# A change to a kernel

A Trainium2 kernel in raw Bass. Each change is traced through the code before it is run; then its result is given, and at the end why.

## The reference

~~~python
import numpy as np
import jax
import jax.numpy as jnp
def _softmax(x, axis=-1):
    return jax.nn.softmax(x, axis=axis)
def _gelu(x):
    return jax.nn.gelu(x, approximate=True)
def _silu(x):
    return jax.nn.silu(x)
def _sigmoid(x):
    return jax.nn.sigmoid(x)
def _layernorm(x, axis=-1, eps=1e-05):
    m = jnp.mean(x, axis=axis, keepdims=True)
    v = jnp.var(x, axis=axis, keepdims=True)
    return (x - m) / jnp.sqrt(v + eps)
def _scatter_add(tgt, idx, src, axis=0):
    return tgt.at[idx].add(src)
def _segment_sum(src, seg, n):
    return jax.ops.segment_sum(src, seg, n)
kernel_name = 'mk_adj_preln_d1_adj_r2_953be4'
def setup_inputs(seed: int=0):
    np.random.seed(seed)
    _w = jnp.asarray
    def _rec_inputs():
        import jax
        import jax.numpy as jnp
        _gk = jax.random.key(seed)
        x = -0.0005207 + 1.001 * jax.random.normal(jax.random.fold_in(_gk, 1), (8192, 128), jnp.float32)
        _a = jax.random.bernoulli(jax.random.fold_in(_gk, 2), 0.00195312, (8192, 8192))
        adj = _a.astype(jnp.int32)
        return (x, adj)
    x, adj = _rec_inputs()
    def _L0_gnn_setup():
        import jax, jax.numpy as jnp
        import numpy as np
        ALPHA = 0.2
        key = jax.random.key(seed)
        k1, k2, k3, k4 = jax.random.split(key, 4)
        N, Fin, Fout = (4096, 128, 128)
        h = jax.random.normal(k1, (N, Fin), dtype=jnp.float32)
        adj = jax.random.randint(k2, (N, N), 0, 2, dtype=jnp.int32)
        wlim = np.sqrt(6.0 / (Fin + Fout)).astype(np.float32)
        W = jax.random.uniform(k3, (Fin, Fout), dtype=jnp.float32, minval=-wlim, maxval=wlim)
        alim = np.sqrt(6.0 / (2 * Fout + 1)).astype(np.float32)
        a = jax.random.uniform(k4, (2 * Fout, 1), dtype=jnp.float32, minval=-alim, maxval=alim)
        return {'h': h, 'adj': adj, 'W': W, 'a': a}
    _L0_gnn_all = _L0_gnn_setup()
    _L0_gnn_in = {k: v for k, v in _L0_gnn_all.items() if k in ('W', 'a')}
    del _L0_gnn_all
    return {'x': x, 'adj': adj, 'L0_gnn_W': _L0_gnn_in['W'], 'L0_gnn_a': _L0_gnn_in['a']}
def reference(x, adj, L0_gnn_W, L0_gnn_a):
    import jax
    import jax.numpy as jnp
    def _L0_gnn_ref(h, adj, W, a):
        import jax, jax.numpy as jnp
        import numpy as np
        ALPHA = 0.2
        Fout = W.shape[1]
        Wh = h @ W
        a1, a2 = (a[:Fout, 0], a[Fout:, 0])
        f1 = Wh @ a1
        f2 = Wh @ a2
        e = jax.nn.leaky_relu(f1[:, None] + f2[None, :], negative_slope=ALPHA)
        e = jnp.where(adj == 0, -jnp.inf, e)
        attention = jax.nn.softmax(e, axis=1)
        h_prime = attention @ Wh
        return h_prime
    h = jnp.maximum(_layernorm(x, axis=-1), 0.0)
    x = x + _L0_gnn_ref(h, adj, L0_gnn_W, L0_gnn_a)
    return x
_drawn_inputs = setup_inputs
def setup_inputs(seed=0):
    import zlib
    import numpy as np
    out = dict(_drawn_inputs(seed))
    spreads = {}
    factors = {}
    for name, (base, spread) in spreads.items():
        noise = np.random.default_rng([zlib.crc32(name.encode()), seed]).standard_normal(out[name].shape)
        drawn = base * np.exp(spread * noise) if base else spread * noise
        out[name] = jnp.asarray(drawn.astype(out[name].dtype))
    for name, factor in factors.items():
        out[name] = (out[name] * factor).astype(out[name].dtype)
    return out
~~~

## The kernel

This version passes the check below. Parts that the changes do not touch are left out, as marked.

~~~python
import math
from contextlib import ExitStack
import concourse.bass as bass
from concourse import mybir
ALU = mybir.AluOpType
ACT = mybir.ActivationFunctionType
AX_X = mybir.AxisListType.X
F32 = mybir.dt.float32
# ... lines 9 to 14 stand in the diff
BANK = 512
CHUNK = PACK * BANK
SLOPE = 0.2
EPS = 1e-5
LOW = 2048.0
NEG = 3.0e38
F2_LIMIT = 6.0
WH_LIMITS = (2.0 ** -8, 2.0 ** 6)
SCALE = 256.0
CAP = 32000.0
# ... lines 25 to 30 stand in the diff
    NB = N // P
    NQ = NB // PACK
    NC = N // CHUNK
    KC = CHUNK // BANK
# ... lines 35 to 40 stand in the diff
    BATCHES = [(0, 1), (1, 4), (4, 8), (8, 12), (12, 16)]
    assert D == P and Fo == P and N % CHUNK == 0 and GC == NQ and UN == NQ and BATCHES[-1][1] == NQ
    def batch_of(g):
        return next(k for k, (lo, hi) in enumerate(BATCHES) if lo <= g < hi)
    with ExitStack() as ctx:
        def sb(name, shape, dt):
            return ctx.enter_context(nc.sbuf_tensor(name, shape, dt))
        def ps(name, shape, dt):
            return ctx.enter_context(nc.psum_tensor(name, shape, dt))
        def sem(name):
            return ctx.enter_context(nc.semaphore(name))
        xm = sb("xm", [P, NQ, BANK], F32)
# ... lines 53 to 64 stand in the diff
        a_sb = sb("a_sb", [P, 2], F32)
        cst = sb("cst", [P, 2], F32)
        stats = sb("stats", [P, NB, 6], F32)
        small = sb("small", [P, 7, NB], F32)
        exps = sb("exps", [P, NB, 2], F32)
        packed = sb("packed", [P, NB, 2], F32)
        low = sb("low", [P, 1], F32)
        lim = sb("lim", [P, 3], F32)
# ... lines 73 to 78 stand in the diff
        stage = ps("stage", [P, 4, BANK], F32)
# ... lines 80 to 95 stand in the diff
        out_dram = out.rearrange("(q p s) d -> p q (s d)", p=P, s=PACK)
# ... lines 97 to 111 stand in the diff
            def load_x(k):
                lo, hi = BATCHES[k]
                sp.dma_start(xm[:, lo:hi, :], x_dram[:, lo:hi, :]).then_inc(x_loaded[k], 16)
            for k in range(len(BATCHES)):
                load_x(k)
            with sp.Fori(0, NQ) as q:
                sp.wait_ge(s["rows_done"], (q + 1) * PACK)
                sp.dma_start(out_dram[:, q, :], xm[:, q, :]).then_inc(s["out_stored"], 16)
            sp.wait_ge(s["flag_ready"], 1)
# ... lines 121 to 124 left out
            with sp.Else():
                sp.dma_start(xm[:], x_dram).then_inc(s["x_again"], 16)
                with sp.Fori(0, NQ) as q:
                    sp.wait_ge(s["rows_done"], NB + (q + 1) * PACK)
                    sp.dma_start(out_dram[:, q, :], xm[:, q, :]).then_inc(s["out_stored"], 16)
                sp.wait_ge(s["out_stored"], 16 * 2 * NQ)
# ... lines 131 to 137 stand in the diff
                                    pattern=[[-1, P]], channel_multiplier=1).then_inc(s["ident_ready"], 1)
# ... lines 139 to 153 stand in the diff
                pass
            with pool.Else():
                pool.wait_ge(s["transposed"], NQ * UN)
                for n in range(GC):
                    load(0, n // PACK, n % PACK)
                with pool.Fori(1, NQ) as q:
                    for c in range(NC):
                        for r in range(PACK):
                            pool.wait_ge(s["g_shift"], (q - 1) * GC + c * PACK + r + 1)
                            load(q, c, r)
        @block.tensor
# ... lines 165 to 175 stand in the diff
            def features(g, h):
                if h == 0:
                    pe.wait_ge(s["ht_ready"], g + 1)
                if g == 0 and h == 0:
                    pe.wait_ge(s["wx_ready"], 2)
                else:
                    pe.wait_ge(s["wh_ready"], 2 * g + h)
                for r in range(2):
                    k = (2 * h + r) * P
# ... lines 185 to 212 stand in the diff
                    w, t = (b * PACK + k) % NW, b * PACK + k
                    st, end = b == 0 and k == 0, b == UN - 1 and k == PACK - 1
                    def high():
                        return nc.tensor.matmul(acc[:, r, 0:2 * E1], wtv[:, w, r, 1, :], pairv[:, t, :, 0:E1],
                                                start=st, stop=end)
                    def lower():
                        return nc.tensor.matmul(acc[:, r, 0:E1], wtv[:, w, r, 0, :], pairv[:, t, 0, 0:E1],
                                                start=False, stop=False)
                    if end:
                        lower()
                        mm = high()
                    else:
                        high()
                        mm = lower()
                if b == UN - 1 and r < PACK - 1:
                    mm.then_inc(s["acc_done"], 1)
                if r == PACK - 1:
                    mm.then_inc(s["used"], 1)
            def unit(u, b, q):
                pe.wait_ge(s["weighted"], u * PACK + PACK)
                for r in range(PACK):
                    if b == 0:
                        pe.wait_ge(s["acc_free"], q * PACK - PACK + r + 1)
# ... lines 236 to 238 left out
            nc.tensor.transpose(acc[:, 0, 0:P], wx[:, 0:Fo], ident[:]).then_inc(s["wtp_ready"], 1)
            pe.wait_ge(s["wt_ready"], 1)
            pe.wait_ge(s["a_loaded"], 16)
            nc.tensor.matmul(acc[:, 1, 0:2], wt[:], a_sb[:], start=True, stop=True).then_inc(s["wap_ready"], 1)
            x_transposes(0)
# ... lines 244 to 262 stand in the diff
                pe.wait_ge(s["pair_ready"], b + 1)
                for r in range(PACK):
# ... lines 265 to 286 stand in the diff
            for k in range(3):
                mm = nc.tensor.matmul(stage[0:1, 0, k * P:(k + 1) * P], lim[:, k:k + 1], ident[:],
                                      start=(k == 0), stop=(k == 2), skip_group_check=True)
            mm.then_inc(s["limits_turned"], 1)
            pe.wait_ge(s["flag_ready"], 1)
# ... lines 292 to 294 left out
            with pe.Else():
                pe.wait_ge(s["acc_free"], NB)
# ... lines 297 to 309 stand in the diff
                        pe.wait_ge(s["g_probs"], at + 1)
                        for k in range(KC):
                            for r in range(PACK):
                                mm = nc.tensor.transpose(stage[:, k, r * P:(r + 1) * P], scoreq[:, k, r, :], ident[:])
                            mm.then_inc(s["g_tp"], 1)
                        for k in range(KC):
                            pe.wait_ge(s["g_t"], at * KC + k + 1)
                            for r in range(PACK):
                                mm = nc.tensor.matmul(acc[:, 0, 0:Fo], probt[:, k, r * P:(r + 1) * P],
# ... lines 319 to 321 left out
                        mm.then_inc(s["g_sums"], 1)
        @block.scalar
        def _(act):
            def normalise(g):
                act.wait_ge(s["ln_ready"], batch_of(g) + 1)
                if g >= 2:
                    act.wait_ge(s["xt_ready"], g - 1)
                for r in range(HALF):
                    t = g * PACK + r
                    mm = nc.scalar.activation(xn[:, g % 2, r * P:(r + 1) * P], xm[:, g, r * P:(r + 1) * P],
                                              ACT.Identity, scale=small[:, 5, t:t + 1], bias=small[:, 6, t:t + 1])
                mm.then_inc(s["xn_ready"], 1)
            def relu(g):
                act.wait_ge(s["xt_ready"], g + 1)
                if g >= 2:
                    act.wait_ge(s["whp_ready"], 2 * (g - 1))
                nc.scalar.activation(ht[:, g % 2, :], stage[:, 2, :], ACT.Relu).then_inc(s["ht_ready"], 1)
            def keep(g, h):
                act.wait_ge(s["whp_ready"], 2 * g + h + 1)
                t = g * PACK + 2 * h
                nc.scalar.activation(wh[:, t:t + 2, :],
                                     stage[:, 3, :].rearrange("p (r c) -> p r c", r=2)[:, :, 0:WC], ACT.Copy
                                     ).then_inc(s["wh_ready"], 1)
            def exponentials(g):
                if g == 0:
                    act.wait_ge(s["cst_ready"], 2)
                act.wait_ge(s["wh_ready"], 2 * g + 2)
                if g >= 2:
                    act.wait_ge(s["pair_ready"], g - 1)
                sl = slice(g * PACK, (g + 1) * PACK)
# ... lines 352 to 357 stand in the diff
                    mm = nc.scalar.activation(tmp[:, g % 2, r, 0:Fo], wh[:, g * PACK + r, 0:Fo], ACT.Identity,
                                              scale=tmp[:, g % 2, r, Fo:E1])
                mm.then_inc(s["scaled_ready"], 1)
            def high_part(g):
# ... lines 362 to 371 stand in the diff
                nc.scalar.activation(small[:, 4, sl], small[:, 1, sl], ACT.Ln).then_inc(s["log_ready"], 1)
                act.wait_ge(s["log_ready"], k + 1)
                nc.scalar.activation(small[:, 3, sl], small[:, 4, sl], ACT.Exp, scale=-0.5
                                     ).then_inc(s["root_ready"], 1)
            act.dma_start(wx[:, 0:Fo], W).then_inc(s["w_loaded"], 16)
# ... lines 377 to 380 left out
            nc.scalar.activation(wt[:], acc[:, 0, 0:P], ACT.Copy).then_inc(s["wt_ready"], 1)
            root(0)
            normalise(0)
            relu(0)
            root(1)
            normalise(1)
            keep(0, 0)
            relu(1)
            keep(0, 1)
# ... lines 390 to 396 stand in the diff
            keep(1, 1)
            exponentials(1)
            normalise(3)
# ... lines 400 to 415 stand in the diff
                    normalise(b + 4)
                if b + 2 < NQ:
                    keep(b + 2, 1)
# ... lines 419 to 436 stand in the diff
                pass
            with act.Else():
                act.wait_ge(s["weighted"], NQ * UN * PACK)
                for q in range(NQ):
                    act.wait_ge(s["rowp_ready"], NQ + q + 1)
                    nc.scalar.activation(f2q[:, q], acc[:, q % 4, :].rearrange("p (s k) -> p s k", k=P), ACT.Copy,
                                         scale=-1.0).then_inc(s["row_ready"], 1)
                with act.Fori(0, NQ) as q:
                    for n in range(GC):
# ... lines 446 to 449 left out
                        for k in range(KC):
                            act.wait_ge(s["g_tp"], at * KC + k + 1)
                            nc.scalar.activation(probt[:, k, :], stage[:, k, :], ACT.Copy).then_inc(s["g_t"], 1)
        @block.vector
        def _(dve):
            steps = [0]
            def then(ins):
                steps[0] += 1
                ins.then_inc(s["dve_step"], 1)
                dve.wait_ge(s["dve_step"], steps[0])
            def statistics(g):
                if any(lo == g for lo, hi in BATCHES):
                    dve.wait_ge(x_loaded[batch_of(g)], 16)
                for r in range(PACK):
                    ins = nc.vector.bn_stats(stats[:, g * PACK + r, :], xm[:, g, r * P:(r + 1) * P])
                if any(hi == g + 1 for lo, hi in BATCHES):
                    then(ins)
            def moments(k):
                sl = slice(BATCHES[k][0] * PACK, BATCHES[k][1] * PACK)
# ... lines 469 to 477 left out
            def inverses(k):
                sl = slice(BATCHES[k][0] * PACK, BATCHES[k][1] * PACK)
# ... lines 480 to 486 left out
                nc.vector.scalar_tensor_tensor(out=shift, in0=total, scalar=-0.5, in1=rstd,
                                               op0=ALU.mult, op1=ALU.mult).then_inc(s["ln_ready"], 1)
            def normalise(g):
                dve.wait_ge(s["ln_ready"], batch_of(g) + 1)
                if g >= 2:
                    dve.wait_ge(s["xt_ready"], g - 1)
                for r in range(HALF, PACK):
                    t = g * PACK + r
                    ins = nc.vector.tensor_scalar(xn[:, g % 2, r * P:(r + 1) * P], xm[:, g, r * P:(r + 1) * P],
                                                  small[:, 5, t:t + 1], small[:, 6, t:t + 1], ALU.mult, ALU.add)
                ins.then_inc(s["xn_dve"], 1)
            def pack(g):
                dve.wait_ge(s["exps_ready"], g + 1)
                sl = slice(g * PACK, (g + 1) * PACK)
                then(nc.vector.tensor_scalar(packedv[:, sl, :, 1], exps[:, sl, :], CAP, CUT, ALU.min, ALU.mult))
                nc.vector.scalar_tensor_tensor(out=packedv[:, sl, :, 0], in0=exps[:, sl, :], scalar=CAP,
                                               in1=packedv[:, sl, :, 1], op0=ALU.min, op1=ALU.subtract
                                               ).then_inc(s["packed_ready"], 1)
            def low_part(g):
                dve.wait_ge(s["high_ready"], g + 1)
                sl = slice(g * PACK, (g + 1) * PACK)
# ... lines 508 to 528 stand in the diff
            moments(0)
            dve.wait_ge(s["wap_ready"], 1)
            nc.vector.tensor_copy(wx[:, Fo:E1], acc[:, 1, 0:1]).then_inc(s["wx_ready"], 1)
            nc.vector.tensor_scalar(wx[:, E1:WC], acc[:, 1, 1:2], -1.0, None, ALU.mult).then_inc(s["wx_ready"], 1)
            inverses(0)
            normalise(0)
            for g in range(1, 4):
                statistics(g)
            moments(1)
            inverses(1)
# ... lines 539 to 544 stand in the diff
            statistics(4)
            statistics(5)
            pack(1)
            statistics(6)
# ... lines 549 to 600 stand in the diff
            then(nc.vector.tensor_scalar(gs[0:1, 0:1], glim[0:1, 0:1], glim[0:1, 1:2], F2_LIMIT, ALU.max, ALU.is_le))
            then(nc.vector.tensor_scalar(gs[0:1, 1:2], glim[0:1, 2:3], square_limits[1], gs[0:1, 0:1],
                                         ALU.is_le, ALU.mult))
# ... lines 604 to 613 stand in the diff
                                               op0=ALU.mult, op1=ALU.add).then_inc(s["rows_done"], 1)
            dve.wait_ge(s["flag_ready"], 1)
            fast = dve.value_load(flag[0:1, 0:1], min_val=0, max_val=1)
# ... lines 617 to 623 stand in the diff
                    nc.vector.memset(gm[:, :, 0:1], -NEG)
                    nc.vector.memset(gm[:, :, 6:7], 0.0)
                    nc.vector.memset(fin[:, :, 0:Fo], 0.0).then_inc(s["g_fin"], 1)
                    dve.wait_ge(s["g_fin"], q * 3 + 1)
                    for n in range(GC):
                        c, r, at = n // PACK, n % PACK, q * GC + n
                        t = q * PACK + r
                        f1t = wh[:, bass.ds(t, 1), Fo:E1].rearrange("p o c -> p (o c)")
# ... lines 632 to 638 stand in the diff
                        nc.vector.scalar_tensor_tensor(out=score, in0=score, scalar=SLOPE, in1=score,
                                                       op0=ALU.mult, op1=ALU.max).then_inc(s["g_step"], 1)
                        dve.wait_ge(s["g_step"], at * GS + 2)
                        nc.vector.tensor_tensor(score, score, drop, ALU.add).then_inc(s["g_step"], 1)
                        dve.wait_ge(s["g_step"], at * GS + 3)
                        nc.vector.reduce_max(m_new, score, AX_X).then_inc(s["g_step"], 1)
# ... lines 645 to 660 left out
                    nc.vector.tensor_tensor(inv[:], gm[:, :, 6], gm[:, :, 7], ALU.mult).then_inc(s["g_fin"], 1)
# ... lines 662 to 689 left out
~~~

## The check

Each version is built for the chip and then run in the instruction-level simulator with its race detector on. The run must end, and the outputs must be finite and agree with the reference within bounds. A version can fail by a data race, a semaphore race, a deadlock, NaN or inf, wrong values, a read of memory that it has not written, or a refusal by the build. The simulator fills memory that was never written with NaN and refuses most reads of bytes that still belong to an earlier tile. The race detector takes semaphore waits and drains, with what follows from them, as order. Queue order serves between TensorE's matmuls and transposes, except in the row-tile case below; on another engine it does not order a compute instruction's write after an earlier compute instruction's read, whatever the distance. It also counts as data races, when nothing orders them, two engines on one PSUM bank and 32-partition quadrant, reads included; two matmuls from different row tiles of one tiling mode into one bank and quadrant; and two Pool instructions in which different Q7 cores both read or both write the same 16 partitions, the cores being counted from each operand's start partition. A wait on an engine's compute instruction covers its earlier compute instructions. Most reads of SBUF or PSUM bytes last written under another tensor's name are refused, padding included.

## Change 1, to the kernel above

~~~diff
--- before.py
+++ after.py
@@ -9,6 +9,7 @@
 F16 = mybir.dt.float16
 BF16 = mybir.dt.bfloat16
 U8 = mybir.dt.uint8
+U16 = mybir.dt.uint16
 I32 = mybir.dt.int32
 P = 128
 PACK = 4
@@ -25,6 +26,9 @@
 CUT = 1.0 - 2.0 ** -11
 TOP = 512.0
 NORM = 1.01
+SECOND = 200.0
+SPLIT = 256.0 / SECOND
+ABOVE = 0.1
 def gat_kernel(nc, x, adj, W, a, out):
     N, D = x.shape
     Fo = W.shape[1]
@@ -35,6 +39,8 @@
     UN = NC * KC
     GC = PACK * NC
     NW = 8
+    MR = 4
+    AHEAD = 8
     HALF = PACK // 2
     E1 = Fo + 1
     WC = Fo + 2
@@ -53,12 +59,12 @@
         masks = sb("masks", [P, GC, CHUNK], U8)
         wh = sb("wh", [P, NB, WC], F32)
         pairs = sb("pairs", [P, NB, 2 * WC], F16)
-        row = sb("row", [P, N], F32)
+        marks = sb("marks", [P, MR, CHUNK], U8)
         wt_ring = sb("wt_ring", [P, NW, BANK], F32)
         xn = sb("xn", [P, 2, BANK], F32)
         ht = sb("ht", [P, 2, BANK], F32)
         tmp = sb("tmp", [P, 2, PACK, E1], F32)
-        fin = sb("fin", [P, PACK, 2 * E1], F32)
+        fin = sb("fin", [P, PACK, E1], F32)
         ident = sb("ident", [P, P], F32)
         wx = sb("wx", [P, WC], F32)
         wt = sb("wt", [P, P], F32)
@@ -73,6 +79,7 @@
         glim = sb("glim", [P, 3], F32)
         gs = sb("gs", [P, 2], F32)
         flag = sb("flag", [P, 1], I32)
+        e_next = sb("e_next", [P, PACK], F32)
         inv = sb("inv", [P, PACK], F32)
         gm = sb("gm", [P, PACK, 8], F32)
         acc = ps("acc", [P, 4, BANK], F32)
@@ -80,16 +87,18 @@
         s = {n: sem(n) for n in (
             "w_loaded", "a_loaded", "x_loaded0", "x_loaded1", "x_loaded2", "x_loaded3", "x_loaded4",
             "adj_loaded0", "adj_loaded1", "adj_loaded2", "adj_loaded3",
+            "adj_second0", "adj_second1", "adj_second2", "adj_second3",
             "first_loaded0", "first_loaded1", "first_loaded2", "first_loaded3",
             "ident_zero", "ident_ready", "cst_ready", "rows_done", "out_stored", "x_again",
-            "dve_step", "var_ready", "log_ready", "root_ready", "ln_ready", "xn_ready", "xn_dve", "xt_ready", "ht_ready", "whp_ready", "wh_ready",
+            "dve_step", "var_ready", "log_ready", "root_ready", "ln_ready", "xn_ready", "xn_dve", "xn_pool", "xt_ready", "ht_ready", "whp_ready", "wh_ready",
             "wtp_ready", "wt_ready", "wap_ready", "wx_ready", "norms_ready",
-            "exps_ready", "packed_ready", "rowp_ready", "row_ready",
+            "exps_ready", "packed_ready", "e_ready", "rowp_ready", "row_ready",
             "scaled_ready", "high_ready", "pair_ready",
-            "limits_ready", "limits_turned", "flag_ready",
-            "transposed", "weighted", "used", "acc_done", "acc_free", "fin_step",
+            "second_ready", "mixed", "marked", "inv_ready", "fin_scaled", "limits_ready", "limits_turned", "flag_ready",
+            "transposed", "weighted", "used", "acc_done", "acc_free",
             "g_fin", "g_step", "g_shift", "g_probs", "g_tp", "g_t", "g_sums")}
         adj_loaded = [s[f"adj_loaded{c}"] for c in range(NC)]
+        adj_second = [s[f"adj_second{c}"] for c in range(NC)]
         first_loaded = [s[f"first_loaded{k}"] for k in range(KC)]
         x_loaded = [s[f"x_loaded{k}"] for k in range(len(BATCHES))]
         x_dram = x.rearrange("(q p s) d -> p q (s d)", p=P, s=PACK)
@@ -97,15 +106,19 @@
         adj_dram = adj.rearrange("(q p s) (c k) -> q s c p k", p=P, s=PACK, k=CHUNK)
         adj_first = adj.rearrange("(q p s) (b k) -> q b p s k", p=P, s=PACK, k=BANK)
         words = masks.bitcast(F32)
+        edges4 = masks.bitcast(I32)[:].rearrange("p (c h a) k -> p c h a k", h=2, a=2)
+        twos = masks.bitcast(U16)[:].rearrange("p (c h a) k -> p c h a k", h=2, a=2)
         pairv = pairs[:].rearrange("p t (h c) -> p t h c", h=2)
+        wtq = wt_ring[:].rearrange("p w (h k) -> p w h k", h=2)
         wtv = wt_ring.bitcast(F16)[:].rearrange("p w (r i h) -> p w r h i", r=PACK, h=2)
         packedv = packed.bitcast(F16)[:].rearrange("p t (e h) -> p t e h", h=2)
+        split = marks.bitcast(U16)
         squares = fin[:, 0, 0:P]
-        f2q = row[:].rearrange("p (q k s) -> p q s k", k=P, s=PACK)
-        flat = pairs.bitcast(F32)[:].rearrange("p t c -> p (t c)")
-        score, drop = flat[:, 0:CHUNK], flat[:, CHUNK:2 * CHUNK]
+        row = pairs.bitcast(F32)[:].rearrange("p t c -> p (t c)")[:, 0:N]
+        f2q = row.rearrange("p (q k s) -> p q s k", k=P, s=PACK)
+        score, drop = (wt_ring[:, k * KC:(k + 1) * KC, :].rearrange("p w k -> p (w k)") for k in range(2))
         scoreq = score.rearrange("p (k i s) -> p k s i", i=P, s=PACK)
-        probt = flat[:, 2 * CHUNK:3 * CHUNK].rearrange("p (k c) -> p k c", c=BANK)
+        probt = marks.bitcast(F32)
         block = ctx.enter_context(nc.Block())
         @block.sync
         def _(sp):
@@ -131,7 +144,8 @@
         @block.gpsimd
         def _(pool):
             def load(q, c, r):
-                nc.gpsimd.dma_start(masks[:, c * PACK + r, :], adj_dram[q, r, c]).then_inc(adj_loaded[c], 16)
+                nc.gpsimd.dma_start(masks[:, c * PACK + r, :], adj_dram[q, r, c]).then_inc(
+                    adj_loaded[c] if r < 2 else adj_second[c], 16)
             nc.gpsimd.memset(ident[:], 0.0).then_inc(s["ident_zero"], 1)
             pool.wait_ge(s["ident_zero"], 1)
             nc.gpsimd.affine_select(out=ident[:], in_=ident[:], compare_op=ALU.not_equal, fill=1.0, base=0,
@@ -139,15 +153,79 @@
             for k in range(KC):
                 nc.gpsimd.dma_start(masks[:, 0:PACK, k * BANK:(k + 1) * BANK],
                                     adj_first[0, k]).then_inc(first_loaded[k], 16)
-            for c in range(1, NC):
+            def mix(u):
+                c, k = u // KC % NC, u % KC
+                if k == 0 and u >= KC:
+                    pool.wait_ge(adj_loaded[c], (u // UN + (1 if c else 0)) * 2 * 16)
+                pool.wait_ge(s["second_ready"], u + 1)
+                sl = slice(k * P, (k + 1) * P)
+                nc.gpsimd.tensor_tensor(edges4[:, c, 0, :, sl], edges4[:, c, 0, :, sl], edges4[:, c, 1, :, sl],
+                                        ALU.add).then_inc(s["mixed"], 1)
+            def second(u):
+                c, k = u // KC % NC, u % KC
+                if u < KC:
+                    pool.wait_ge(first_loaded[k], 16)
+                elif k == 0:
+                    pool.wait_ge(adj_second[c], (u // UN + (1 if c else 0)) * 2 * 16)
+                sl = slice(k * BANK // 2, (k + 1) * BANK // 2)
+                nc.gpsimd.tensor_scalar(twos[:, c, 1, :, sl], twos[:, c, 1, :, sl], SECOND, None, ALU.mult
+                                        ).then_inc(s["second_ready"], 1)
+            def normalise(g):
+                pool.wait_ge(s["ln_ready"], batch_of(g) + 1)
+                pool.wait_ge(s["xt_ready"], g - 1)
+                for r in range(HALF, PACK):
+                    t = g * PACK + r
+                    ins = nc.gpsimd.tensor_scalar(xn[:, g % 2, r * P:(r + 1) * P], xm[:, g, r * P:(r + 1) * P],
+                                                  small[:, 5, t:t + 1], small[:, 6, t:t + 1], ALU.mult, ALU.add)
+                ins.then_inc(s["xn_pool"], 1)
+            def load_second(n):
+                pool.wait_ge(s["mixed"], (n - NC + 1) * KC)
+                for r in (2, 3):
+                    load(n // NC, n % NC, r)
+            def load_first(n):
+                pool.wait_ge(s["transposed"], (n - NC + 1) * KC)
+                for r in (0, 1):
+                    load(n // NC, n % NC, r)
+            def scaled(g):
+                pool.wait_ge(s["exps_ready"], g + 1)
+                nc.gpsimd.tensor_tensor(tmp[:, g % 2, :, 0:Fo], wh[:, g * PACK:(g + 1) * PACK, 0:Fo],
+                                        tmp[:, g % 2, :, Fo:E1].to_broadcast([P, PACK, Fo]), ALU.mult
+                                        ).then_inc(s["scaled_ready"], 1)
+            def outputs(q):
+                pool.wait_ge(s["fin_scaled"], q + 1)
+                y = xm[:, q, :].rearrange("p (r k) -> p r k", r=PACK)
+                nc.gpsimd.tensor_tensor(y, fin[:, :, 0:Fo], y, ALU.add).then_inc(s["rows_done"], PACK)
+            def load_rows(c):
                 pool.wait_ge(x_loaded[c + 1], 16)
                 for r in range(PACK):
                     load(0, c, r)
-            with pool.Fori(1, NQ) as q:
-                for c in range(NC):
-                    pool.wait_ge(s["transposed"], (q - 1) * UN + (c + 1) * KC)
-                    for r in range(PACK):
-                        load(q, c, r)
+            for u in range(KC):
+                second(u)
+                mix(u)
+            for c in range(1, NC):
+                load_rows(c)
+            load_second(NC)
+            for b in range(UN):
+                if b % KC == 2:
+                    load_first(NC + b // KC)
+                if b + 1 < NQ:
+                    scaled(b + 1)
+                if b + 4 < NQ:
+                    normalise(b + 4)
+                second(b + KC)
+                mix(b + KC)
+                if b % KC == KC - 1:
+                    load_second(NC + 1 + b // KC)
+            for n in range(NC - 1, NQ * NC - 2):
+                if NC <= n < NQ * NC - NC:
+                    load_first(n + NC)
+                for k in range(KC):
+                    mix((n + 2) * KC + k)
+                if n + 2 + NC < NQ * NC:
+                    load_second(n + 2 + NC)
+                if n >= NC and n % NC == 2:
+                    outputs(n // NC - 1)
+            outputs(NQ - 2)
             pool.wait_ge(s["flag_ready"], 1)
             fast = pool.value_load(flag[0:1, 0:1], min_val=0, max_val=1)
             with pool.If(fast):
@@ -165,11 +243,12 @@
         def _(pe):
             def x_transposes(g):
                 pe.wait_ge(s["xn_ready"], g + 1)
-                pe.wait_ge(s["xn_dve"], g + 1)
-                if g == 1 or g == 3:
+                if g < 4:
+                    pe.wait_ge(s["xn_dve"], g + 1)
+                else:
+                    pe.wait_ge(s["xn_pool"], g - 3)
+                if g:
                     pe.wait_ge(s["ht_ready"], g)
-                elif g >= 2:
-                    pe.wait_ge(s["row_ready"], 1 if g == 2 else g - 2)
                 for r in range(PACK):
                     mm = nc.tensor.transpose(stage[:, 2, r * P:(r + 1) * P], xn[:, g % 2, r * P:(r + 1) * P], ident[:])
                 mm.then_inc(s["xt_ready"], 1)
@@ -185,28 +264,17 @@
                     mm = nc.tensor.matmul(stage[:, 3, r * 256:r * 256 + WC], ht[:, g % 2, k:k + P], wx[:],
                                           start=(r == 0), stop=(r == 1), skip_group_check=True)
                 mm.then_inc(s["whp_ready"], 1)
-            def spread(g):
-                pe.wait_ge(s["packed_ready"], g + 1)
-                if g == 0:
-                    pe.wait_ge(s["ht_ready"], 2)
-                elif g + 2 < NQ:
-                    pe.wait_ge(s["ht_ready"], g + 3)
-                else:
-                    pe.wait_ge(s["row_ready"], g)
-                for r in range(PACK):
-                    t = g * PACK + r
-                    mm = nc.tensor.transpose(stage[:, 2, r * P:(r + 1) * P],
-                                             packed[:, t, 0:1].to_broadcast([P, P]), ident[:])
-                mm.then_inc(s["rowp_ready"], 1)
-            def transposes(bank, b, q, first=False):
-                c, kk = b // KC, b % KC
-                if first and c == 0:
-                    pe.wait_ge(first_loaded[kk], 16)
-                elif kk == 0:
-                    pe.wait_ge(adj_loaded[c], q * PACK * 16 + (PACK * 16 if c else 0))
+            def spread(bank):
                 for r in range(PACK):
                     mm = nc.tensor.transpose(stage[:, bank, r * P:(r + 1) * P],
-                                             words[:, c * PACK + r, kk * P:(kk + 1) * P], ident[:])
+                                             e_next[:, r:r + 1].to_broadcast([P, P]), ident[:])
+                mm.then_inc(s["rowp_ready"], 1)
+            def transposes(bank, b, u):
+                c, kk = b // KC, b % KC
+                pe.wait_ge(s["mixed"], u + 1)
+                for r in range(2):
+                    mm = nc.tensor.transpose(stage[:, bank, r * P:(r + 1) * P], words[:, c * PACK + r, kk * P:(kk + 1) * P],
+                                             ident[:])
                 mm.then_inc(s["transposed"], 1)
             def products(b, r):
                 for k in range(PACK):
@@ -244,19 +312,17 @@
             features(0, 0)
             x_transposes(1)
             features(0, 1)
-            spread(0)
-            transposes(0, 0, 0, first=True)
+            transposes(0, 0, 0)
+            pe.wait_ge(s["e_ready"], 1)
+            spread(1)
             features(1, 0)
             x_transposes(2)
             features(1, 1)
             pe.wait_ge(s["norms_ready"], 1)
             for b in range(UN):
-                if b >= 1:
-                    pe.wait_ge(s["weighted"], b * PACK)
-                if b + 1 < UN:
-                    transposes((b + 1) % 2, b + 1, 0, first=True)
-                else:
-                    transposes(0, 0, 1)
+                if b == 0:
+                    pe.wait_ge(s["marked"], 1)
+                    transposes(0, 1, 1)
                 if b + 3 < NQ:
                     x_transposes(b + 3)
                 pe.wait_ge(s["weighted"], b * PACK + PACK)
@@ -265,22 +331,31 @@
                     products(b, r)
                     if b + 2 < NQ and r == 0:
                         features(b + 2, 0)
-                    if b + 1 < NQ and r == 1:
-                        spread(b + 1)
                     if b + 2 < NQ and r == 2:
                         features(b + 2, 1)
-            transposes(1, 1, 1)
-            pe.wait_ge(s["row_ready"], NQ)
-            transposes(2, 2, 1)
-            with pe.Fori(1, NQ - 1) as q:
+                    if b == UN - 2 and r == 1:
+                        pe.wait_ge(s["wh_ready"], 2 * NQ)
+                        pe.wait_ge(s["e_ready"], 2)
+                        spread(3)
+                    if r == 2:
+                        pe.wait_ge(s["marked"], b + 2 if b + 2 < UN else UN)
+                        transposes(0 if b + 2 <= UN else 2, (b + 2) % UN, b + 2)
+            def group(q, bank):
                 for b in range(UN):
-                    pe.wait_ge(s["weighted"], (q * UN + b) * PACK)
-                    transposes((b + 3) % 4, (b + 3) % UN, q + (b + 3) // UN)
+                    pe.wait_ge(s["marked"], q * UN + b + 1)
+                    transposes(b % 2 * 2, (b + 2) % UN, q * UN + b + 2)
                     unit(q * UN + b, b, q)
+                    if b == 2:
+                        pe.wait_ge(s["weighted"], q * UN * PACK)
+                        pe.wait_ge(s["e_ready"], q + 2)
+                        spread(bank)
+            with pe.Fori(0, (NQ - 2) // 2) as p:
+                group(p * 2 + 1, 1)
+                group(p * 2 + 2, 3)
             for b in range(UN):
-                if b + 3 < UN:
-                    pe.wait_ge(s["weighted"], ((NQ - 1) * UN + b) * PACK)
-                    transposes((b + 3) % 4, b + 3, NQ - 1)
+                if b + 2 < UN:
+                    pe.wait_ge(s["marked"], (NQ - 1) * UN + b + 1)
+                    transposes(b % 2 * 2, b + 2, (NQ - 1) * UN + b + 2)
                 unit((NQ - 1) * UN + b, b, NQ - 1)
             pe.wait_ge(s["limits_ready"], 1)
             pe.wait_ge(s["weighted"], NQ * UN * PACK)
@@ -297,13 +372,13 @@
                 pe.wait_ge(s["weighted"], NQ * UN * PACK)
                 for q in range(NQ):
                     if q >= 4:
-                        pe.wait_ge(s["row_ready"], NQ + q - 3)
+                        pe.wait_ge(s["row_ready"], q - 3)
                     for r in range(PACK):
                         t = q * PACK + r
                         mm = nc.tensor.transpose(acc[:, q % 4, r * P:(r + 1) * P],
                                                  wh[:, t, E1:WC].to_broadcast([P, P]), ident[:])
                     mm.then_inc(s["rowp_ready"], 1)
-                pe.wait_ge(s["row_ready"], 2 * NQ)
+                pe.wait_ge(s["row_ready"], NQ)
                 with pe.Fori(0, NQ) as q:
                     for n in range(GC):
                         c, at = n // PACK, q * GC + n
@@ -352,6 +427,29 @@
                 nc.scalar.activation(exps[:, sl, :], wh[:, sl, Fo:WC], ACT.Exp, scale=1.0 - SLOPE, bias=cst[:, 0:1])
                 nc.scalar.activation(tmp[:, g % 2, :, Fo:E1], wh[:, sl, E1:WC], ACT.Exp, scale=-1.0,
                                      bias=cst[:, 1:2]).then_inc(s["exps_ready"], 1)
+            def unpack(bank, u, b):
+                act.wait_ge(s["transposed"], u + 1)
+                if bank or b >= MR:
+                    act.wait_ge(s["weighted"], (u + 1 - MR) * PACK)
+                nc.scalar.activation(split[:, b % MR, :].rearrange("p (s w) -> p s w", s=PACK),
+                                     stage[:, bank, 0:BANK // 2].bitcast(U8).rearrange("p (w s) -> p s w", s=PACK),
+                                     ACT.Copy, scale=SPLIT, bias=ABOVE).then_inc(s["marked"], 1)
+            def second(q, b):
+                c, k = b // KC, b % KC
+                if k == 0:
+                    act.wait_ge(adj_second[c], (q + (1 if c else 0)) * 2 * 16)
+                sl = slice(k * BANK // 2, (k + 1) * BANK // 2)
+                nc.scalar.activation(twos[:, c, 1, :, sl], twos[:, c, 1, :, sl], ACT.Copy, scale=SECOND
+                                     ).then_inc(s["second_ready"], 1)
+            def steady(q, b, more=True):
+                unpack(b % 2 * 2, q * UN + b, b)
+                if more:
+                    second(q + (b + AHEAD) // UN, (b + AHEAD) % UN)
+            def divided(q):
+                act.wait_ge(s["inv_ready"], q + 1)
+                for r in range(PACK):
+                    mm = nc.scalar.activation(fin[:, r, 0:Fo], fin[:, r, 0:Fo], ACT.Identity, scale=inv[:, r:r + 1])
+                mm.then_inc(s["fin_scaled"], 1)
             def scaled(g):
                 act.wait_ge(s["exps_ready"], g + 1)
                 for r in range(PACK):
@@ -362,10 +460,6 @@
                 act.wait_ge(s["scaled_ready"], g + 1)
                 nc.scalar.activation(pairv[:, g * PACK:(g + 1) * PACK, 0, 0:E1], tmp[:, g % 2],
                                      ACT.Copy, scale=1.0 / LOW).then_inc(s["high_ready"], 1)
-            def keep_row(g):
-                act.wait_ge(s["rowp_ready"], g + 1)
-                nc.scalar.activation(row[:, g * BANK:(g + 1) * BANK], stage[:, 2, :], ACT.Copy
-                                     ).then_inc(s["row_ready"], 1)
             def root(k):
                 sl = slice(BATCHES[k][0] * PACK, BATCHES[k][1] * PACK)
                 act.wait_ge(s["var_ready"], k + 1)
@@ -390,7 +484,7 @@
             exponentials(0)
             scaled(0)
             high_part(0)
-            keep_row(0)
+            unpack(0, 0, 0)
             keep(1, 0)
             normalise(2)
             relu(2)
@@ -400,16 +494,16 @@
             nc.scalar.activation(squares, acc[:, 0, 0:P], ACT.Square,
                                  accum_out=lim[:, 2:3]).then_inc(s["norms_ready"], 1)
             for b in range(UN):
-                if b + 1 < NQ:
-                    scaled(b + 1)
+                if b + 1 < UN:
+                    unpack(0, b + 1, b + 1)
+                    if b + 1 >= UN + KC - AHEAD:
+                        second(1, b + 1 + AHEAD - UN)
                 if b + 3 < NQ:
                     relu(b + 3)
                 if b + 1 < NQ:
                     high_part(b + 1)
                 if b + 2 < NQ:
                     keep(b + 2, 0)
-                if b + 1 < NQ:
-                    keep_row(b + 1)
                 if b == 0:
                     root(2)
                 if b + 4 < NQ:
@@ -419,18 +513,19 @@
                     exponentials(b + 2)
                 if b == 3 or b == 7:
                     root(3 + b // 7)
-            def evacuate(q):
-                for r in range(PACK):
-                    if r < PACK - 1:
-                        act.wait_ge(s["acc_done"], q * (PACK - 1) + r + 1)
-                    else:
-                        act.wait_ge(s["used"], (q + 1) * UN)
-                    nc.scalar.activation(fin[:, r, :], acc[:, r, 0:2 * E1], ACT.Copy).then_inc(s["acc_free"], 1)
-            act.wait_ge(s["norms_ready"], 1)
-            evacuate(0)
-            with act.Fori(1, NQ) as q:
-                act.wait_ge(s["rows_done"], q * PACK)
-                evacuate(q)
+            steady(1, 0)
+            steady(1, 1)
+            with act.Fori(1, NQ - 1) as q:
+                for b in range(2, UN):
+                    steady(q, b)
+                    if b == 6:
+                        divided(q - 1)
+                steady(q + 1, 0)
+                steady(q + 1, 1)
+            for b in range(2, UN):
+                steady(NQ - 1, b, more=b + AHEAD < UN)
+                if b == 6:
+                    divided(NQ - 2)
             act.wait_ge(s["flag_ready"], 1)
             fast = act.value_load(flag[0:1, 0:1], min_val=0, max_val=1)
             with act.If(fast):
@@ -508,21 +603,35 @@
                 nc.vector.scalar_tensor_tensor(out=pairv[:, sl, 1, 0:E1], in0=pairv[:, sl, 0, 0:E1],
                                                scalar=-LOW, in1=tmp[:, g % 2], op0=ALU.mult,
                                                op1=ALU.add).then_inc(s["pair_ready"], 1)
-            def weights(bank, b, e_row):
-                marks = stage[:, bank, :].bitcast(U8).rearrange("p (w s) -> p s w", s=PACK)
+            def take(q, r):
+                if r < PACK - 1:
+                    dve.wait_ge(s["acc_done"], q * (PACK - 1) + r + 1)
+                else:
+                    dve.wait_ge(s["used"], (q + 1) * UN)
+                nc.vector.scalar_tensor_tensor(out=fin[:, r, :], in0=acc[:, r, E1:2 * E1], scalar=1.0 / LOW,
+                                               in1=acc[:, r, 0:E1], op0=ALU.mult, op1=ALU.add
+                                               ).then_inc(s["acc_free"], 1)
+            def weights(bank, b, between=None):
+                edges = marks[:, b % MR, :].rearrange("p (s w h) -> p s h w", s=PACK, h=2)
+                e_row = stage[:, bank, :].rearrange("p (h k) -> p h k", h=2)
                 for k in range(PACK):
                     t = b * PACK + k
-                    nc.vector.scalar_tensor_tensor(out=wt_ring[:, t % NW, :], in0=e_row,
-                                                   scalar=packed[:, t, 1:2], in1=marks[:, k, :],
+                    nc.vector.scalar_tensor_tensor(out=wtq[:, t % NW], in0=e_row,
+                                                   scalar=packed[:, t, 1:2], in1=edges[:, k],
                                                    op0=ALU.max, op1=ALU.mult).then_inc(s["weighted"], 1)
+                    if between is not None:
+                        take(between, k)
             def first_weights(b):
                 dve.wait_ge(s["packed_ready"], b + 1)
                 if b == 0:
-                    dve.wait_ge(s["row_ready"], 1)
-                dve.wait_ge(s["transposed"], b + 1)
+                    dve.wait_ge(s["rowp_ready"], 1)
+                dve.wait_ge(s["marked"], b + 1)
                 if b >= 2:
                     dve.wait_ge(s["used"], b - 1)
-                weights(b % 2, b, row[:, 0:BANK])
+                weights(1, b)
+            def next_group(q):
+                dve.wait_ge(s["rowp_ready"], q)
+                nc.vector.tensor_copy(e_next[:], packed[:, bass.ds(q * PACK, PACK), 0]).then_inc(s["e_ready"], 1)
             nc.vector.memset(cst[:, 0:1], float(math.log(SCALE))).then_inc(s["cst_ready"], 1)
             nc.vector.memset(cst[:, 1:2], float(math.log(TOP * LOW) - F2_LIMIT)).then_inc(s["cst_ready"], 1)
             statistics(0)
@@ -539,6 +648,8 @@
             normalise(1)
             normalise(2)
             pack(0)
+            dve.wait_ge(s["packed_ready"], 1)
+            nc.vector.tensor_copy(e_next[:], packed[:, 0:PACK, 0]).then_inc(s["e_ready"], 1)
             low_part(0)
             first_weights(0)
             normalise(3)
@@ -549,52 +660,43 @@
             statistics(7)
             moments(2)
             for b in range(UN):
+                if b + 8 < NQ:
+                    statistics(b + 8)
                 if b + 1 < NQ:
                     first_weights(b + 1)
                     low_part(b + 1)
                 if b == 0:
                     inverses(2)
-                if b + 4 < NQ:
-                    normalise(b + 4)
-                if b + 8 < NQ:
-                    statistics(b + 8)
+                    next_group(1)
                 if b == 3 or b == 7:
                     moments(3 + b // 7)
                 if b + 2 < NQ:
                     pack(b + 2)
                 if b == 3 or b == 7:
                     inverses(3 + b // 7)
-            def finish(q, step):
-                if step == 0:
-                    dve.wait_ge(s["acc_free"], q * PACK + PACK)
-                    nc.vector.scalar_tensor_tensor(out=fin[:, :, 0:E1], in0=fin[:, :, E1:2 * E1],
-                                                   scalar=1.0 / LOW, in1=fin[:, :, 0:E1], op0=ALU.mult,
-                                                   op1=ALU.add).then_inc(s["fin_step"], 1)
-                if step == 1:
-                    dve.wait_ge(s["fin_step"], q * 2 + 1)
-                    nc.vector.reciprocal(inv[:], fin[:, :, Fo]).then_inc(s["fin_step"], 1)
-                if step == 2:
-                    dve.wait_ge(s["fin_step"], q * 2 + 2)
-                    for r in range(PACK):
-                        o = xm[:, bass.ds(q, 1), r * P:(r + 1) * P].rearrange("p o d -> p (o d)")
-                        nc.vector.scalar_tensor_tensor(out=o, in0=fin[:, r, 0:Fo], scalar=inv[:, r:r + 1], in1=o,
-                                                       op0=ALU.mult, op1=ALU.add).then_inc(s["rows_done"], 1)
-            def rows(q):
-                e_row = row[:, bass.ds(q * BANK, BANK)]
+            def rows(q, bank, more=True):
+                dve.wait_ge(s["rowp_ready"], q + 1)
+                if more:
+                    next_group(q + 1)
                 for b in range(UN):
                     u = q * UN + b
-                    dve.wait_ge(s["transposed"], u + 1)
+                    dve.wait_ge(s["marked"], u + 1)
                     dve.wait_ge(s["used"], u - 1)
-                    weights(b % 4, b, e_row)
-                    if 2 <= b <= 4:
-                        finish(q - 1, b - 2)
+                    if b == 0:
+                        dve.wait_ge(s["rows_done"], (q - 1) * PACK)
+                    weights(bank, b, between=q - 1 if b == 0 else None)
+                    if b == 2:
+                        dve.wait_ge(s["acc_free"], q * PACK)
+                        nc.vector.reciprocal(inv[:], fin[:, :, Fo]).then_inc(s["inv_ready"], 1)
             f2 = wh[:, :, E1]
             nc.vector.reduce_max(lim[:, 0:1], f2, AX_X)
             then(nc.vector.tensor_reduce(low[:], f2, AX_X, ALU.min))
             nc.vector.tensor_scalar(lim[:, 1:2], low[:], -1.0, None, ALU.mult).then_inc(s["limits_ready"], 1)
-            dve.wait_ge(s["row_ready"], NQ)
-            with dve.Fori(1, NQ) as q:
-                rows(q)
+            dve.wait_ge(s["norms_ready"], 1)
+            with dve.Fori(0, (NQ - 2) // 2) as p:
+                rows(p * 2 + 1, 3)
+                rows(p * 2 + 2, 1)
+            rows(NQ - 1, 3, more=False)
             dve.wait_ge(s["limits_turned"], 1)
             square_limits = [v * v / (NORM * D) for v in WH_LIMITS]
             then(nc.vector.reduce_max(glim[0:1, :], stage[0:1, 0, 0:3 * P].rearrange("p (k i) -> p k i", k=3), AX_X))
@@ -604,10 +706,10 @@
             nc.vector.tensor_scalar(flag[0:1, :], glim[0:1, 2:3], square_limits[0], gs[0:1, 1:2],
                                     ALU.is_ge, ALU.mult).then_inc(s["flag_ready"], 1)
             q = NQ - 1
+            dve.wait_ge(s["rows_done"], q * PACK)
             for r in range(PACK):
+                take(q, r)
                 dve.wait_ge(s["acc_free"], q * PACK + r + 1)
-                then(nc.vector.scalar_tensor_tensor(out=fin[:, r, 0:E1], in0=fin[:, r, E1:2 * E1], scalar=1.0 / LOW,
-                                                    in1=fin[:, r, 0:E1], op0=ALU.mult, op1=ALU.add))
                 then(nc.vector.reciprocal(inv[:, r:r + 1], fin[:, r, Fo:E1]))
                 o = xm[:, q, r * P:(r + 1) * P]
                 nc.vector.scalar_tensor_tensor(out=o, in0=fin[:, r, 0:Fo], scalar=inv[:, r:r + 1], in1=o,
@@ -617,7 +719,7 @@
             with dve.If(fast):
                 pass
             with dve.Else():
-                dve.wait_ge(s["row_ready"], 2 * NQ)
+                dve.wait_ge(s["row_ready"], NQ)
                 dve.wait_ge(s["x_again"], 16)
                 GS = 8
                 with dve.Fori(0, NQ) as q:
@@ -632,7 +734,8 @@
                         sl = slice(c * CHUNK, (c + 1) * CHUNK)
                         m_run, m_new, shift, gap = (gm[:, r, k:k + 1] for k in (0, 1, 2, 3))
                         part, scale, total, valid = (gm[:, r, k:k + 1] for k in (4, 5, 6, 7))
-                        dve.wait_ge(adj_loaded[c], NQ * PACK * 16 + q * PACK * 16 + (PACK * 16 if c else 0))
+                        loaded = adj_loaded[c] if r < 2 else adj_second[c]
+                        dve.wait_ge(loaded, NQ * 2 * 16 + q * 2 * 16 + (2 * 16 if c else 0))
                         nc.vector.tensor_scalar(drop, masks[:, n, :], 1.0, NEG, ALU.subtract, ALU.mult)
                         nc.vector.tensor_scalar(score, row[:, sl], f1t, None, ALU.add).then_inc(s["g_step"], 1)
                         dve.wait_ge(s["g_step"], at * GS + 1)
~~~

### Trace

1. Hunks in order.
   - Constants U16, SECOND=200, SPLIT=1.28, ABOVE=0.1, MR=4, AHEAD=8.
   - `row` (32 KiB) goes, `marks` [P,4,2048] U8 comes. `fin` halves, `e_next` is new.
   - New semaphores: adj_second, xn_pool, e_ready, second_ready, mixed, marked, inv_ready, fin_scaled.
   - New views: edges4, twos, wtq, split. The fallback scratch moves onto wt_ring, pairs and marks.
   - Pool gains second, mix, normalise, scaled, outputs and unrolled loads.
   - PE makes two mask transposes per unit, with spread in stage banks 1/3.
   - ACT gains unpack, second and divided; it loses keep_row and evacuate.
   - DVE gains take and next_group; weights read the e row from PSUM. The fallback waits are rescaled.

2. Encoding. NQ=16, NC=4, KC=4, UN=16. `second` multiplies u16 words of 0/1 bytes by 200: at most 257*200=51400, which fits and is exact in fp32. `mix` is a Pool int32 add, which the Trainium skill's GPSIMD page calls exact and wrapping when all three operands share one 32-bit integer dtype. Bytes become 0, 1, 200 or 201. Is a word NaN as fp32? The top byte is at most 0xC9, so its exponent is never all ones. Unpack: 1.28v+0.1 gives 0.1, 1.38, 256.1, 257.38, that is 0, 1, 256, 257 under rounding or truncation. The low byte is rows r=0,1 and the high byte r=2,3, matching `"p (s w h) -> p s h w"` against wtq's h halves. The values are right.

3. New operands. `weights` has one PSUM input (e_row) and one SBUF input (edges). `take` reads two acc tensors, `in0=acc[:, r, E1:2 * E1]` and `in1=acc[:, r, 0:E1]`: two PSUM inputs to one VectorE instruction. The Trainium skill's PSUM page says VectorE may take at most one tensor input from PSUM, and that the chip reads the second as zeros without reporting an error. That is a real fault on the chip. Whether the builder refuses it or the simulator models the zeros is not stated, so it is a candidate for H or F.

4. Stage banks. First pass: masks use bank 0, the e row bank 1, x transposes bank 2, features bank 3. PE writes unit b+2 after marked b+2, so unpack of b+1 is over. Units 16 (bank 0) and 17 (bank 2) come at b=14 and 15; bank 2's last relu precedes, since features(15,0) waits ht_ready 16. spread(3) at b=14 waits wh_ready 32. Later, `group(q)` writes unit u after marked u-1, so u-2 in that bank is unpacked. spread(bank) waits weighted 64q, which covers the last readers of that bank. There are 1+1+14=16 spreads, matching rowp_ready 16 for rows(15). e_ready for group q needs q+2: the initial copy, next_group(1), ..., next_group(q+1). Closed.

5. marks ring: `if bank or b >= MR` drops the weighted wait for b=0 and 2 in the steady part. Can unit 16 overwrite slot 0 while DVE reads unit 12? Unpack 16 waits transposed 17. PE issues that transpose at b=14, after `pe.wait_ge(s["weighted"], b * PACK + PACK)`=60, and unit 12 needs 52. For unit 18, PE has passed weighted 64 and unit 14 needs 60. Closed through PE.

6. adj_second[1] counts 32 after load_rows(1) and 64 after load_second(5). mix(16) needs adj_loaded[0] 32, from load_first(4). load_first(4) at Pool b=2 waits transposed 4, made at PE b=1, which needs only Pool work from b=1 and earlier. No cycle appears. outputs(0) comes at n=6 and outputs(14) after the loop; the rows_done counts of DVE agree.

7. second_ready. Incrementers: Pool `second(u)` for u=0..3 and `second(b + KC)` up to 19, that is 20 increments. ACT: `if b + 1 >= UN + KC - AHEAD: second(1, b + 1 + AHEAD - UN)`, first at ACT b=11 as second(1,4), unit 20; then 21 to 23, then 24 in steady(1,0). Waiter: Pool `pool.wait_ge(s["second_ready"], u + 1)` in mix(u), right after its own second(u). Totals line up, but is Pool's increment 20 ordered before ACT's first?

8. ACT's order at b=11. Before second(1,4) it has waited scaled_ready 12 (high_part(11) at b=10), hence Pool's scaled(11) at Pool b=10, and transposed 13, hence mixed 13. It also waits adj_second[1] 64, issued by Pool at b=3. So Pool is known to have passed second(13) and mix(13), at b=9. In Pool b=10, scaled(11) is followed by load_first(6), normalise(14), second(14), mix(14). Actually load_first comes before scaled in that iteration (b%4==2), which leaves the same remainder: normalise(14), second(14), mix(14).

9. Nothing ACT waited on comes after second(14). Pool has 14 increments (units 0..13); ACT's unit 20 makes 15. mix(14) waits for 15. So either Pool's second(14) or ACT's second(20) can satisfy it. In the second case mix(14) reads `twos[:, 3, 1, ...]` bytes that second(14) is still writing. Could another wait hold ACT? relu(13) needs xt_ready 14, so Pool normalise(13) at b=9. None closes it. At ACT b=12 the same holds one unit on: high_part(12) implies scaled(12) at Pool b=11, while mix(15) waits 16 with two ACT increments possible. It repeats up to mix(19).

10. Other shared semaphores. scaled_ready: ACT's scaled(0) precedes exps_ready 2, which Pool's scaled(1) awaits; ordered. rows_done: DVE's final increments follow its wait on 15*4 from Pool; ordered. second_ready alone lacks such a handover.

11. Weighing. The handover on second_ready, from Pool to ACT with Pool's units 14..19 outstanding, lets one wait be met by increments of two engines; it is reached in the first group, and no printed wait orders them. `take`, with two PSUM inputs, first executes in rows(1), after this, and would come first only if the builder refuses it. A data race between second(14) and mix(14) is the consequence of the same fault. The forecast is a semaphore race, with a build refusal or wrong values from `take` as the alternatives.

Verdict before the run: it fails with a semaphore race (chance of passing: 8 in 100).

### Result

The version was refused by the build.

~~~text
AssertionError: scalar_tensor_tensor: in0 and in1 cannot both be in PSUM; an instruction reads at most one non-scalar input from PSUM (copy one to SBUF first)
  line 697, in _: rows(p * 2 + 1, 3)
  line 687, in rows: weights(bank, b, between=q - 1 if b == 0 else None)
  line 623, in weights: take(between, k)
  line 611, in take: nc.vector.scalar_tensor_tensor(out=fin[:, r, :], in0=acc[:, r, E1:2 * E1], scalar=1.0 / LOW,
~~~

## Trying a fix

Step 3 found it: the refusal at lines 611, 623, 687 and 697 is `take` with both `in0` and `in1` from `acc`. One part must first reach SBUF, with a wait. Steps 7 to 9's fault in `second_ready` also needs separate counts for Pool and ACT.

~~~diff
--- before.py
+++ after.py
@@ -96,5 +96,5 @@
             "scaled_ready", "high_ready", "pair_ready",
             "second_ready", "mixed", "marked", "inv_ready", "fin_scaled", "limits_ready", "limits_turned", "flag_ready",
-            "transposed", "weighted", "used", "acc_done", "acc_free",
+            "transposed", "weighted", "used", "acc_done", "acc_free", "low_taken", "second_act",
             "g_fin", "g_step", "g_shift", "g_probs", "g_tp", "g_t", "g_sums")}
         adj_loaded = [s[f"adj_loaded{c}"] for c in range(NC)]
@@ -158,5 +158,8 @@
                 if k == 0 and u >= KC:
                     pool.wait_ge(adj_loaded[c], (u // UN + (1 if c else 0)) * 2 * 16)
-                pool.wait_ge(s["second_ready"], u + 1)
+                if u < UN + KC:
+                    pool.wait_ge(s["second_ready"], u + 1)
+                else:
+                    pool.wait_ge(s["second_act"], u + 1 - UN - KC)
                 sl = slice(k * P, (k + 1) * P)
                 nc.gpsimd.tensor_tensor(edges4[:, c, 0, :, sl], edges4[:, c, 0, :, sl], edges4[:, c, 1, :, sl],
@@ -441,5 +444,5 @@
                 sl = slice(k * BANK // 2, (k + 1) * BANK // 2)
                 nc.scalar.activation(twos[:, c, 1, :, sl], twos[:, c, 1, :, sl], ACT.Copy, scale=SECOND
-                                     ).then_inc(s["second_ready"], 1)
+                                     ).then_inc(s["second_act"], 1)
             def steady(q, b, more=True):
                 unpack(b % 2 * 2, q * UN + b, b)
@@ -609,7 +612,9 @@
                 else:
                     dve.wait_ge(s["used"], (q + 1) * UN)
-                nc.vector.scalar_tensor_tensor(out=fin[:, r, :], in0=acc[:, r, E1:2 * E1], scalar=1.0 / LOW,
-                                               in1=acc[:, r, 0:E1], op0=ALU.mult, op1=ALU.add
-                                               ).then_inc(s["acc_free"], 1)
+                nc.vector.tensor_scalar(fin[:, r, :], acc[:, r, E1:2 * E1], 1.0 / LOW, None, ALU.mult
+                                        ).then_inc(s["low_taken"], 1)
+                dve.wait_ge(s["low_taken"], q * PACK + r + 1)
+                nc.vector.tensor_tensor(fin[:, r, :], acc[:, r, 0:E1], fin[:, r, :], ALU.add
+                                        ).then_inc(s["acc_free"], 1)
             def weights(bank, b, between=None):
                 edges = marks[:, b % MR, :].rearrange("p (s w h) -> p s h w", s=PACK, h=2)
~~~

Each instruction of `take` now reads one PSUM tensor, the wait on `low_taken` orders the pair, and `acc_free` follows both reads. Pool's 20 increments and ACT's, counted from unit 20, no longer mix. `low_taken` reaches 64 over 16 groups. The refusal hid everything the simulator checks: the new Pool and ACT integer paths, register-valued waits and the `marks` ring could still fail, but the counts recounted agree, so a pass is somewhat more likely. Chance of passing: 66 in 100.

The patched version passed the check.

The run confirms that `take` builds once its two PSUM reads are split, and that values and order hold in the simulator; the patched version was not run on a chip. The patch cures the fault and keeps `take` on VectorE, giving up the single fused instruction: each block now has two instructions and a wait on `low_taken`. The separate `second_act` count was not tested alone, so its need is not proven.

## Why change 1 failed

The deciding rule is the one-PSUM-input rule of the Trainium skill's PSUM page, which the build enforces for two tensor inputs of one VectorE instruction; a constant scalar does not count. The kernel before the change was protected by `evacuate`: ScalarE copied `acc[:, r, 0:2 * E1]` to `fin`, and VectorE combined the halves in SBUF.

On a chip. The build refuses this version, so no program exists and nothing reaches a chip.

The trace in hindsight. Step 3 had the cause, with the page's rule beside it. It then left it open: "Whether the builder refuses it or the simulator models the zeros is not stated".

Step 11 ranked it by execution: "first executes in rows(1), after this". That is true of the execution order, and step 11 adds that `take` "would come first only if the builder refuses it"; what was wrong is to make the race the forecast. The check says each version "is built for the chip and then run", so an operand refusal in any unit precedes every race of the first group. In step 2 the bound on the top byte does not by itself exclude an all-ones exponent, since 0x7F lies below 0xC9; the conclusion holds because the bytes are only 0, 1, 200 or 201.

Steps 7 to 9 recount correctly, but the refusal kept that race from being run. The patched version removes it together with the operand fault, by counting ScalarE's increments in `second_act`, so its pass does not show whether the race detector would have objected.

To carry over. When a change merges a PSUM evacuation with the arithmetic after it, check the memory of each tensor input of the new VectorE instruction: two in PSUM break the one-PSUM-input rule. Rank such an operand fault above any race, because the build comes before the run.
